# A change to a kernel

A Trainium2 kernel in raw Bass. Each change is traced through the code before it is run; then its result is given, and at the end why.

## The inputs

From the reference program:

~~~python
kernel_name = 'mk_prb_d1_jaxref_r4_0ad9c4'
_drawn_inputs = setup_inputs
def setup_inputs(seed: int=0):
    np.random.seed(seed)
    _w = jnp.asarray
    def _L0_attn_setup():
        import jax, jax.numpy as jnp
        import numpy as np
        NUM_HEADS = 16
        PHI = 1.6180339887
        STRIDE = 4
        LOCAL = 8
        def _strided_allowed(S):
            i = jnp.arange(S)[:, None]
            j = jnp.arange(S)[None, :]
            return (j % STRIDE == 0) | (jnp.abs(i - j) <= LOCAL)
        key = jax.random.key(seed)
        ks = jax.random.split(key, 6)
        B, S, H = (2, 512, 256)
        scale = H ** (-0.5)
        x = jax.random.normal(ks[0], (B, S, H), jnp.float32)
        q_w = jax.random.normal(ks[1], (H, H), jnp.float32) * scale
        k_w = jax.random.normal(ks[2], (H, H), jnp.float32) * scale
        v_w = jax.random.normal(ks[3], (H, H), jnp.float32) * scale
        o_w = jax.random.normal(ks[4], (H, H), jnp.float32) * scale
        o_b = jax.random.normal(ks[5], (H,), jnp.float32) * 0.01
        unity_scale = jnp.asarray(PHI, jnp.float32)
        return {'x': x, 'q_w': q_w, 'k_w': k_w, 'v_w': v_w, 'o_w': o_w, 'o_b': o_b, 'unity_scale': unity_scale}
    _L0_attn_in = _L0_attn_setup()
    def _L0_ffn_setup():
        import jax, jax.numpy as jnp
        import numpy as np
        FP8_MAX = 448.0
        key = jax.random.key(seed)
        k_x, k_w, k_b = jax.random.split(key, 3)
        B, S, IN, OUT = (4, 2048, 256, 256)
        x = jax.random.normal(k_x, (B, S, IN), dtype=jnp.float32)
        w_fp32 = jax.random.normal(k_w, (OUT, IN), dtype=jnp.float32)
        weight_fp8 = w_fp32.astype(jnp.float8_e4m3fn).astype(jnp.float32)
        bias = jax.random.normal(k_b, (OUT,), dtype=jnp.float32)
        input_scale = jnp.ones((1,), dtype=jnp.float32)
        weight_scale = jnp.ones((1,), dtype=jnp.float32)
        return {'x': x, 'weight_fp8': weight_fp8, 'bias': bias, 'input_scale': input_scale, 'weight_scale': weight_scale}
    _L0_ffn_in = _L0_ffn_setup()
    _d = {'L0_attn_x': _L0_attn_in['x'], 'L0_attn_q_w': _L0_attn_in['q_w'], 'L0_attn_k_w': _L0_attn_in['k_w'], 'L0_attn_v_w': _L0_attn_in['v_w'], 'L0_attn_o_w': _L0_attn_in['o_w'], 'L0_attn_o_b': _L0_attn_in['o_b'], 'L0_attn_unity_scale': _L0_attn_in['unity_scale'], 'L0_ffn_weight_fp8': _L0_ffn_in['weight_fp8'], 'L0_ffn_bias': _L0_ffn_in['bias'], 'L0_ffn_input_scale': _L0_ffn_in['input_scale'], 'L0_ffn_weight_scale': _L0_ffn_in['weight_scale']}
    _x0 = _d['L0_attn_x']
    _d['L0_attn_x'] = jax.random.normal(jax.random.fold_in(jax.random.key(seed), 1), (4, 2048, 256), dtype=_x0.dtype)
    del _x0
    return _d
def setup_inputs(seed=0):
    import zlib
    import numpy as np
    out = dict(_drawn_inputs(seed))
    spreads = {}
    factors = {'L0_attn_q_w': 8.0,
     'L0_attn_k_w': 8.0,
     'L0_attn_v_w': 8.0,
     'L0_attn_o_w': 8.0,
     'L0_attn_o_b': 200.0,
     'L0_ffn_bias': 3.561}
    for name, (base, spread) in spreads.items():
        noise = np.random.default_rng([zlib.crc32(name.encode()), seed]).standard_normal(out[name].shape)
        drawn = base * np.exp(spread * noise) if base else spread * noise
        out[name] = jnp.asarray(drawn.astype(out[name].dtype))
    for name, factor in factors.items():
        out[name] = (out[name] * factor).astype(out[name].dtype)
    return out
~~~

## The kernel

This version passes the check below. Parts that the changes do not touch are left out, as marked.

~~~python
from contextlib import ExitStack
import concourse.bass as bass
from concourse import mybir
F32 = mybir.dt.float32
BF16 = mybir.dt.bfloat16
F16 = mybir.dt.float16
I32 = mybir.dt.int32
ALU = mybir.AluOpType
ACT = mybir.ActivationFunctionType
AX_X = mybir.AxisListType.X
B, S, H = 4, 2048, 256
NH, D = 16, 16
P = 128
KC = H // P
CH = 512
TT = CH // P
CPB = S // CH
G, HG = 4, 4
# ... lines 19 to 26 left out
KR = 6 * D
# ... lines 28 to 32 left out
VW = 2 * D
# ... lines 34 to 47 left out
def load_k(eng, dram, k_op, loaded, it, rows=range(len(K_PARTS))):
    for i in rows:
        to = k_op[i * D:(i + 1) * D].rearrange("r (h s) -> r h s", h=HG)
        src = dram["qk"][1][K_PARTS[i], it].rearrange("(r h) s -> r h s", h=HG)
        eng.dma_start(to[:, :, 0:NS], src[:, :, 0:NS]).then_inc(loaded, 16)
        eng.dma_start(to[:, :, NS + WPAD:WPAD + S], src[:, :, NS:]).then_inc(loaded, 16)
def load_q(eng, dram, q_op, loaded, it, queries, slot):
    for i, part in enumerate(Q_PARTS):
        eng.dma_start(q_op[i * D:(i + 1) * D, slot],
                      dram["qk"][0][part, it].rearrange("(r h) s -> r h s", h=HG)[:, :, queries * CH:(queries + 1) * CH]
                      ).then_inc(loaded, 16)
def part_project(nc, io, dram, keep, ctx):
    with ExitStack() as memory:
        def sb(name, shape, dt=F32):
            return memory.enter_context(nc.sbuf_tensor(name, shape, dt))
        def sem(name):
            return ctx.enter_context(nc.semaphore(name))
        ps = memory.enter_context(nc.psum_tensor("ps_project", [P, 8, CH], F32))
        ps_q, ps_t, ps_k, ps_v = (ps[:, 2 * i:2 * i + 2, :] for i in range(4))
# ... lines 67 to 81 left out
        xnT = sb("xnT", [P, 2, KC, CH])
        qk_parts = sb("qk_parts", [P, 2, 2, PARTS, KC, CH], BF16)
        rest = sb("rest", [P, 2, KC, CH])
        v_sb = sb("v_sb", [P, 2, TT, NH, VW])
        quant = sb("quant", [P, KC, CH])
        power = sb("power", [P, KC, CH])
        y8 = sb("y8", [P, 2, KC, CH], F16)
# ... lines 89 to 101 left out
        pads_set = sem("pads_set")
# ... lines 103 to 135 left out
        zeros = spare[0:NIT, -LOCAL * HG * VW // 2:]
# ... lines 137 to 141 left out
        def by_stride(keys):
            ns = CH // STRIDE
            return keys[:, :, 0:ns], keys[:, :, ns:].rearrange("p i (g r) -> p i g r", r=STRIDE - 1)
        def sync_project(sp):
# ... lines 146 to 156 left out
            sp.dma_start(keep["k_op"][KR:P], io["near_k"].bitcast(BF16)).then_inc(keep["bands_loaded"], 16)
            for slot in range(QSLOTS):
                sp.dma_start(keep["q_op"][KR:P, slot], io["near_q"].bitcast(BF16)[:, slot * CH:(slot + 1) * CH].unsqueeze(1)
                             .broadcast_to([P - KR, HG, CH])).then_inc(keep["bands_loaded"], 16)
            sp.dma_start(keep["wo"][:], io["o_w"].rearrange("(k p) f -> p k f", p=P)).then_inc(rest_loaded, 16)
            sp.wait_ge(zeros_set, 1)
            for edge in (0, LOCAL + S):
                for half_edge in range(2):
                    rows = slice(edge + half_edge * LOCAL // 2, edge + (half_edge + 1) * LOCAL // 2)
                    sp.dma_start(dram["v"][:, rows, :].rearrange("i t w -> i (t w)"), zeros).then_inc(pads_stored, 16)
            def body(j, n):
# ... lines 168 to 177 left out
                ns = CH // STRIDE
                for w, part in ((0, 0), (0, 1), (1, 0), (0, 2), (1, 1), (None, None), (1, 2)):
                    if w is None:
                        sp.wait_ge(v_copied, c + 1)
                        for t in range(TT):
                            row = LOCAL + cq * CH + t * P
                            sp.dma_start(dram["v"][bass.ds(b4, G), row:row + P, :].rearrange("g p w -> p g w"),
                                         v_sb[:, k, t].rearrange("p (g h) w -> p g (h w)", g=G)).then_inc(v_stored[k], 16)
                        continue
                    sp.wait_ge((hi_ready, mid_ready, lo_ready)[part], 2 * c + w + 1)
                    spans = [(cq * ns, 0, ns), (NS + cq * (CH - ns), ns, CH)] if w else [(cq * CH, 0, CH)]
                    pairs = dram["qk"][w][part].rearrange("(m u) r s -> m (u r) s", u=2)
# ... lines 190 to 193 left out
                if isinstance(c, int) and c == B * CPB - CPB:
                    for par in range(2):
                        sp.wait_ge(qk_stored[par], 16 * 9 * half(j, n))
                    load_k(sp, dram, keep["k_op"], keep["k_loaded"][0], 0)
                if isinstance(c, int) and B * CPB - CPB <= c < B * CPB - CPB + 3:
                    first = c - (B * CPB - CPB)
                    load_q(sp, dram, keep["q_op"], keep["q_loaded"][first], 0, first, first)
            chunks(sp, body)
            sp.wait_ge(pads_stored, 16 * 4)
        def gpsimd_project(pool):
            nc.gpsimd.memset(zeros, 0.0).then_inc(zeros_set, 1)
            heads_k = keep["k_op"][0:KR].rearrange("r (h s) -> r h s", h=HG)
            nc.gpsimd.memset(heads_k[:, :, NS:NS + WPAD], 0.0).then_inc(pads_set, 1)
            nc.gpsimd.memset(heads_k[:, :, WPAD + S:], 0.0).then_inc(pads_set, 1)
            nc.gpsimd.memset(v_sb[:, 0, :, :, D:VW], 1.0).then_inc(v_set, 1)
            nc.gpsimd.memset(v_sb[:, 1, :, :, D:VW], 1.0).then_inc(v_set, 1)
# ... lines 210 to 228 left out
        def scalar_project(act):
# ... lines 230 to 234 left out
            def body(j, n):
# ... lines 236 to 263 left out
                if main:
# ... lines 265 to 276 left out
                    nc.scalar.activation(
                        v_sb[:, k].rearrange("p t h w -> p (t h) w")[:, :, 0:D],
                        ps_v.rearrange("p a (t w) -> p (a t) w", w=D), ACT.Copy).then_inc(v_copied, 1)
# ... lines 280 to 286 left out
        def vector_project(dve):
# ... lines 288 to 304 left out
            def variance(j, n):
# ... lines 306 to 308 left out
                done = 7 * c
                if isinstance(c, int):
                    dve.wait_ge(stat, done + 1)
# ... lines 312 to 314 left out
                dve.wait_ge(stat, done + 2)
                nc.vector.tensor_scalar(var[:], mv[:, :, 1], EPS, None, ALU.add).then_inc(var_ready, 1)
            def deviation(j, n):
# ... lines 318 to 320 left out
                done = 7 * c
                dve.wait_ge(dev_ready, c + 1)
                nc.vector.reciprocal(newton[:, 0], dev[:]).then_inc(stat, 1)
                dve.wait_ge(stat, done + 3)
                nc.vector.tensor_tensor(newton[:, 1], newton[:, 0], newton[:, 0], ALU.mult).then_inc(stat, 1)
                dve.wait_ge(stat, done + 4)
                nc.vector.tensor_tensor(newton[:, 2], newton[:, 1], var[:], ALU.mult).then_inc(stat, 1)
                dve.wait_ge(stat, done + 5)
                nc.vector.tensor_scalar(newton[:, 1], newton[:, 2], -0.5, 1.5, ALU.mult, ALU.add).then_inc(stat, 1)
                dve.wait_ge(stat, done + 6)
                nc.vector.tensor_tensor(rstd[:], newton[:, 1], newton[:, 0], ALU.mult).then_inc(stat, 1)
            def normalise(j, n):
# ... lines 333 to 335 left out
                done = 7 * c
                dve.wait_ge(stat, done + 7)
# ... lines 338 to 408 left out
            nc.vector.tensor_scalar(unity[:, 2:3], unity[:, 1:2], 0.5 * D ** -0.5, 0.5 * D ** -0.5, ALU.mult,
# ... lines 410 to 445 left out
                    if not (isinstance(c, int) and c < 1):
                        pe.wait_ge(rest_ready, 2 * c)
                    if isinstance(c, int) and c == 0:
                        pe.wait_ge(wk_loaded, 16)
                    for m in range(KC):
                        for i in range(KC):
                            last = nc.tensor.matmul(ps_k[:, m], wk[:, i, m * P:(m + 1) * P], xnT[:, k, i],
                                                    start=(i == 0), stop=(i == KC - 1))
                    last.then_inc(k_ready, 1)
                    if not (isinstance(c, int) and c < 1):
                        pe.wait_ge(v_copied, c)
                    if isinstance(c, int) and c == 0:
                        pe.wait_ge(wv_loaded, 16)
                    for t in range(TT):
                        for i in range(KC):
                            last = nc.tensor.matmul(ps_v[:, t // 2, t % 2 * H:(t % 2 + 1) * H],
                                                    xnT[:, k, i, t * P:(t + 1) * P], wv[:, i],
                                                    start=(i == 0), stop=(i == KC - 1))
                    last.then_inc(v_ready, 1)
                    if isinstance(c, int) and c == 0:
                        pe.wait_ge(w8_ready, 1)
                    pe.wait_ge(y8_ready, c + 1)
                    if ahead:
                        pe.wait_ge(xnT_ready, c + 2)
                    else:
                        pe.wait_ge(base_ready, c)
                    for t in range(TT):
                        for i in range(KC):
                            for part in range(2):
                                last = nc.tensor.matmul(ps_f[:, t // 2, t % 2 * H:(t % 2 + 1) * H],
                                                        y8[:, k, i, t * P:(t + 1) * P], w8_parts[:, part, i],
                                                        start=(i == 0 and part == 0),
                                                        stop=(i == KC - 1 and part == 1))
                    last.then_inc(f_ready, 1)
            chunks(pe, body)
        done = dict(f_ready=f_ready, lo_ready=lo_ready, mid_ready=mid_ready, rest_ready=rest_ready, v_copied=v_copied,
                    base_ready=base_ready, bias_ready=bias_ready, masks_ready=masks_ready, rest_loaded=rest_loaded,
                    qk_stored=qk_stored, v_stored=v_stored, pads_set=pads_set)
        return done, (sync_project, gpsimd_project, scalar_project, vector_project, tensor_project)
ROUNDS = NS // P + 1
# ... lines 486 to 507 stand in the diff
            if (-1 <= s and s + 1 < STEPS if kind == ("negmax",) else 0 <= s < STEPS)]
def part_attend(nc, io, dram, keep, out, ctx, done):
    class Step:
        def __init__(self, j, n):
            self.j, self.n = j, n
        def at(self, d=0):
            return 2 * CPB * self.j + self.n + d
        def exists(self, d=0):
            return not isinstance(self.at(d), int) or 0 <= self.at(d) < STEPS
        def queries(self, d=0):
            return (self.n + d) % CPB
        def slot(self, d=0):
            return (self.n + d) % QSLOTS
        def iteration(self, d=0):
            return 2 * self.j + (self.n + d) // CPB
        def parity(self, d=0):
            return (self.n + d) // CPB % 2
        def half_iteration(self, d=0):
            return self.j + (self.n + d) // CPB // 2
        def entries(self):
            return entries(self.n)
        def begun(self, d=0):
            if isinstance(self.at(d), int):
                return sum(len(entries(s)) for s in range(FIRST, self.at(d)))
            return ENTRIES * self.at(d) + 1
        def entry(self, kind, d=0):
            return self.begun(d) + entries(self.n + d).index(kind) + 1
# ... lines 535 to 541 stand in the diff
    def sb(name, shape, dt=F32):
        return ctx.enter_context(nc.sbuf_tensor(name, shape, dt))
    def sem(name):
        return ctx.enter_context(nc.semaphore(name))
    ps = ctx.enter_context(nc.psum_tensor("ps_attend", [P, 8, CH], F32))
    ps_s = [ps[:, i] for i in (2, 3, 6)]
    ps_u = [ps[:, i] for i in (0, 1, 4, 5)]
    ps_o = ps[:, 7]
    q_op = keep["q_op"]
    k_op = [keep["k_op"], sb("k_op1", [P, HG * SK], BF16)]
    v_op = [sb(f"v_op{i}", [P, NS // P + S // P, HG * VW]) for i in range(2)]
    probs = sb("probs", [P, ROUNDS, HG, CH])
    out_rows = sb("out_rows", [P, OUTS, CH])
    peak_far = sb("peak_far", [P, HG, TT])
    peak_near = sb("peak_near", [P, HG, TT])
    peak = sb("peak", [P, 2, HG, TT])
    peak_rest = sb("peak_rest", [P, HG, TT])
    negmax = sb("negmax", [P, 2, PARTS, HG, TT], BF16)
    negmax_rows = sb("negmax_rows", [PARTS * HG * TT, 2, P], BF16)
    sums = sb("sums", [P, HG * CH // P])
    shares = sb("shares", [P, HG * CH // P])
    share_rows = sb("share_rows", [P, CH])
    pads_set = done["pads_set"]
    q_loaded = keep["q_loaded"]
    k_loaded = keep["k_loaded"]
    v_loaded = [sem(f"v_loaded{i}") for i in range(2)]
    s_ready = sem("s_ready")
    s_used = sem("s_used")
    pv_done = sem("pv_done")
    out_copied = sem("out_copied")
    u_ready = sem("u_ready")
    u_used = sem("u_used")
    peak_ready = sem("peak_ready")
    peak_chain = sem("peak_chain")
    negmax_ready = sem("negmax_ready")
    negmax_loaded = sem("negmax_loaded")
    sums_loaded = sem("sums_loaded")
    shares_ready = sem("shares_ready")
    shares_stored = sem("shares_stored")
    shares_loaded = sem("shares_loaded")
    attn_ready = sem("attn_ready")
    attn_stored = [sem(f"attn_stored{i}") for i in range(OUTS)]
    heads_loaded = [sem(f"heads_loaded{i}") for i in range(CPB)]
    y_ready = sem("y_ready")
    bias_added = sem("bias_added")
    total_ready = sem("total_ready")
    out_stored = sem("out_stored")
    heads = q_op[:].bitcast(F32).rearrange("p n (i h) q -> p n i (h q)", i=KC)
    ps_y = [ps[:, 2 * i:2 * i + 2] for i in range(CPB)]
    last_y = [ps[:, i] for i in (6, 7, 0, 1)]
    base = keep["base"].rearrange("p (c t) f -> p c (t f)", t=TT)
    out_tiles = out.rearrange("b (c t p) f -> (b c) p t f", t=TT, p=P)
    def load_heads(eng, b, n, i):
        rows = dram["attn"][bass.ds(b * G + 2 * i, 2), :, n * CH:(n + 1) * CH]
        eng.dma_start(heads[:, n, i], rows.rearrange("g r s -> (g r) s")).then_inc(heads_loaded[n], 16)
    def window(h, tile):
        return h * SK + NS + WSTEP * tile
    def gpsimd_attend(pool):
        pool.wait_ge(done["base_ready"], B * CPB)
        heads_k = k_op[1][0:KR].rearrange("r (h s) -> r h s", h=HG)
        nc.gpsimd.memset(heads_k[:, :, NS:NS + WPAD], 0.0).then_inc(pads_set, 1)
        nc.gpsimd.memset(heads_k[:, :, WPAD + S:], 0.0).then_inc(pads_set, 1)
        def add_bias(c):
            rows = base[:, c].rearrange("p (t f) -> p t f", t=TT)
            nc.gpsimd.tensor_tensor(rows, rows, keep["bias"][:].unsqueeze(1).broadcast_to([P, TT, H]),
                                    ALU.add).then_inc(bias_added, 1)
        def body(st):
            if st.exists(-3):
                rows = out_rows[:, (st.n - 3) % OUTS]
# ... lines 611 to 621 stand in the diff
                pool.wait_ge(peak_chain, done + 2)
                nc.gpsimd.tensor_copy(parts[:, 1], peak_rest[:]).then_inc(peak_chain, 1)
                pool.wait_ge(peak_chain, done + 3)
                nc.gpsimd.tensor_tensor(parts[:, 2], peak_rest[:], parts[:, 1],
                                        ALU.subtract).then_inc(negmax_ready, 1)
            if st.exists() and st.n % G == 1:
                add_bias(st.n // G)
        unrolled(body)
    def sync_attend(sp):
        def load_v(it, par, windows=range(-1, STRIDE - 1)):
            v = dram["v"][it]
            for r in windows:
                if r < 0:
                    to, src = v_op[par][:, 0:NS // P, :], v[LOCAL:LOCAL + S, :].rearrange(
                        "(c p r) w -> r p c w", p=P, r=STRIDE)[0]
                else:
                    to = v_op[par][r:WIN:STRIDE - 1, NS // P:, :]
                    src = bass.AP(tensor=v.tensor, offset=v.offset + (1 + r) * HG * VW,
                                  ap=[[STRIDE * HG * VW, WIN // 3], [P * HG * VW, S // P], [1, HG * VW]])
                sp.dma_start(to, src).then_inc(v_loaded[par], 16)
        sp.wait_ge(done["base_ready"], B * CPB)
        sp.wait_ge(done["mid_ready"], 2 * B * CPB)
        sp.wait_ge(done["v_copied"], B * CPB)
        for k in range(2):
            sp.wait_ge(done["qk_stored"][k], 16 * 9 * B * CPB // 2)
            sp.wait_ge(done["v_stored"][k], 16 * TT * B * CPB // 2)
        load_v(0, 0)
        sp.dma_start(k_op[1][KR:P], io["near_k"].bitcast(BF16)).then_inc(keep["bands_loaded"], 16)
        def load_piece(st, piece):
            place, it, par = st.queries(), st.iteration(CPB), st.parity(CPB)
            if not st.exists() or not st.exists(CPB - place):
                return
            if place < 2:
                n = 2 * place + piece
                rows = range(n * len(K_PARTS) // 4, (n + 1) * len(K_PARTS) // 4)
                load_k(sp, dram, k_op[par], k_loaded[par], it, rows)
            else:
                if st.n >= CPB and place == 2 and piece == 0:
                    sp.wait_ge(pv_done, ROUNDS * st.at(-2))
                r = 2 * (place - 2) + piece - 1
                load_v(it, par, range(r, r + 1))
        def body(st):
            if st.n >= 1:
                sp.wait_ge(s_ready, st.begun())
            if st.exists(-2):
                sp.wait_ge(shares_ready, st.at(-1))
                if st.exists(-3):
                    sp.wait_ge(shares_loaded, 16 * st.at(-2))
                sp.dma_start(dram["shares"].rearrange("h (p w) -> (h p) w", w=HG * CH // P), shares[:]
                             ).then_inc(shares_stored, 16)
            if st.n < 0:
                pass
            elif st.exists(3):
                load_q(sp, dram, q_op, q_loaded[st.slot(3)], st.iteration(3), st.queries(3), st.slot(3))
            elif st.at(3) < STEPS + CPB:
                if st.at(3) == STEPS:
                    for k in range(OUTS):
                        sp.wait_ge(attn_stored[k], 16 * HG * len(range(k, G * CPB, OUTS)))
                for i in range(KC):
                    load_heads(sp, 0, st.slot(3), i)
            load_piece(st, 0)
            if st.exists(-3):
                sp.wait_ge(attn_ready, st.at(-2))
            if st.exists(-2):
                sp.wait_ge(shares_stored, 16 * st.at(-1))
                sp.dma_start(share_rows[:], dram["shares"].unsqueeze(1).broadcast_to([HG, VW, CH])
                             ).then_inc(shares_loaded, 16)
            if st.exists(-3):
                cols = slice(st.queries(-3) * CH, (st.queries(-3) + 1) * CH)
                for h in range(HG):
                    sp.dma_start(dram["attn"][st.iteration(-3), h * D:(h + 1) * D, cols],
                                 out_rows[h * VW:h * VW + D, (st.n - 3) % OUTS]
                                 ).then_inc(attn_stored[(st.n - 3) % OUTS], 16)
            load_piece(st, 1)
        unrolled(body)
        totals = keep["base"].rearrange("p (c t) f -> p c t f", t=TT)
        with sp.Fori(0, B * CPB - 1) as c:
            sp.wait_ge(total_ready, c + 1)
            sp.dma_start(out_tiles[c], totals[:, c]).then_inc(out_stored, 16)
        for t in range(TT):
            sp.wait_ge(total_ready, B * CPB + t)
            sp.dma_start(out_tiles[B * CPB - 1, :, t], totals[:, B * CPB - 1, t]).then_inc(out_stored, 16)
        sp.wait_ge(out_stored, 16 * (B * CPB - 1 + TT))
    def scalar_attend(act):
        def copy_out(st):
            rows = out_rows[:, (st.n - 1) % OUTS]
            act.wait_ge(pv_done, ROUNDS * st.at())
            if st.exists(-1 - OUTS):
                act.wait_ge(attn_stored[(st.n - 1) % OUTS], 16 * HG * ((st.n - 1) // OUTS))
            nc.scalar.activation(rows, ps_o, ACT.Copy).then_inc(out_copied, 1)
        def move_sums(st):
            act.wait_ge(out_copied, st.at())
            if st.exists(-2):
                act.wait_ge(shares_ready, st.at(-1))
            act.dma_start(sums[:], out_rows[D::VW, (st.n - 1) % OUTS].rearrange("h (p w) -> h p w", w=HG * CH // P)
                          ).then_inc(sums_loaded, 16)
        def move_negmax(st):
            act.wait_ge(s_used, st.entry(("negmax",)))
            act.dma_start(q_op[KM:P, st.slot(1)].rearrange("a h (t q) -> a (h t) q", q=P),
                          negmax_rows[:, st.n % 2]).then_inc(negmax_loaded, 16)
        def body(st):
            todo = st.entries()
            for kind in todo:
                act.wait_ge(s_ready, st.entry(kind))
                if kind[0] == "negmax":
                    if st.n >= 1:
                        act.wait_ge(negmax_loaded, 16 * st.at())
                    ins = nc.scalar.activation(negmax_rows[:, st.n % 2],
                                               ps_s[st.bank(kind)][0:PARTS * HG * TT, 0:P], ACT.Copy)
                elif kind[0] == "far":
                    r, h = kind[1:]
                    if h == 0 and st.n >= 1:
                        act.wait_ge(pv_done, ROUNDS * st.at(-1) + r + 1)
                    ins = nc.scalar.activation(probs[:, r, h], ps_s[st.bank(kind)], ACT.Exp)
                else:
                    h = kind[1]
                    if h == 0 and st.n >= 1:
                        act.wait_ge(pv_done, ROUNDS * st.at())
                    ins = nc.scalar.activation(probs[0:WIN, ROUNDS - 1, h], ps_s[st.bank(kind)][0:WIN], ACT.Exp)
                ins.then_inc(s_used, 1)
                if kind == COPY_AFTER and st.n >= 1:
                    copy_out(st)
                if kind == MOVE_AFTER and st.n >= 1:
                    move_sums(st)
                if ("negmax",) in todo:
                    if kind == LOAD_AFTER or st.n == -1:
                        move_negmax(st)
            if st.n == STEPS:
                copy_out(st)
                move_sums(st)
        act.wait_ge(keep["bands_loaded"], 16 * (QSLOTS + 1))
        act.wait_ge(done["base_ready"], B * CPB)
        for k in range(2):
            act.wait_ge(done["qk_stored"][k], 16 * 9 * B * CPB // 2)
            act.wait_ge(done["v_stored"][k], 16 * TT * B * CPB // 2)
        unrolled(body)
        for k in range(OUTS):
            act.wait_ge(attn_stored[k], 16 * HG * len(range(k, (B - 1) * G * CPB, OUTS)))
        with act.Fori(1, B - 1) as j:
            for n in range(CPB):
                act.wait_ge(y_ready, CPB * j + n - CPB + 1)
                for i in range(KC):
                    load_heads(act, j, n, i)
        for n in range(CPB):
            act.wait_ge(y_ready, (B - 2) * CPB + n + 1)
            if n == 0:
                for k in range(OUTS):
                    act.wait_ge(attn_stored[k], 16 * HG * len(range(k, STEPS, OUTS)))
            for i in range(KC):
                load_heads(act, B - 1, n, i)
    def vector_attend(dve):
        def body(st):
            def turn_sums():
                dve.wait_ge(sums_loaded, 16 * st.at())
# ... lines 776 to 790 stand in the diff
                else:
                    tile = kind[1]
                    ins = nc.vector.tensor_reduce(peak_near[:, :, tile],
# ... lines 794 to 804 stand in the diff
            c = CPB * j + n
            dve.wait_ge(y_ready, c + 1)
            nc.vector.tensor_tensor(base[:, c], ps_y[n].rearrange("p a f -> p (a f)"), base[:, c],
                                    ALU.add).then_inc(total_ready, 1)
        with dve.Fori(0, B - 1) as j:
            for n in range(CPB):
                total(j, n)
        for n in range(CPB - 1):
            total(B - 1, n)
        for t in range(TT):
            rows = keep["base"][:, B * S // P - TT + t]
            dve.wait_ge(y_ready, B * CPB + t)
            nc.vector.tensor_tensor(rows, last_y[t][:, 0:H], rows, ALU.add).then_inc(total_ready, 1)
    def tensor_attend(pe):
        def score(st, kind):
            q, k, bank = q_op[:, st.slot()], k_op[st.parity()], ps_s[st.bank(kind)]
            if st.n == -1:
                pe.wait_ge(done["base_ready"], B * CPB)
                pe.wait_ge(done["v_copied"], B * CPB)
            if kind == ("far", 0, 0):
                pe.wait_ge(negmax_loaded, 16 * st.at(1))
            if not (st.n <= 0 and st.entry(kind) <= S_BANKS):
                pe.wait_ge(s_used, st.entry(kind) - S_BANKS)
            if kind[0] == "negmax":
                pe.wait_ge(negmax_ready, st.at(2))
                parts = negmax[:, (st.n + 1) % 2].rearrange("p a h t -> p (a h t)")
                ins = nc.tensor.matmul(bank[0:PARTS * HG * TT, 0:P], parts, keep["ident_bf"][:], start=True, stop=True)
            elif kind[0] == "far":
                r, h = kind[1:]
                ins = nc.tensor.matmul(bank, k[:, h * SK + r * P:h * SK + (r + 1) * P], q[:, h],
                                       start=True, stop=True)
            else:
                h = kind[1]
                for t in range(TT):
                    at = window(h, st.queries() * TT + t)
                    ins = nc.tensor.matmul(bank[0:WIN, t * P:(t + 1) * P], k[:, at:at + WIN],
                                           q[:, h, t * P:(t + 1) * P], start=True, stop=True)
# ... lines 842 to 864 stand in the diff
        def weigh(st, d, r):
            v = v_op[st.parity(d)]
            if r == 0:
                if st.queries(d) == 0:
                    pe.wait_ge(v_loaded[st.parity(d)], 64 * (st.half_iteration(d) + 1))
                if st.n + d >= 1:
                    pe.wait_ge(out_copied, st.at(d))
            if r < ROUNDS - 1:
                pe.wait_ge(s_used, st.entry(("far", r, HG - 1), d))
                for h in range(HG):
                    ins = nc.tensor.matmul(ps_o[h * VW:(h + 1) * VW], v[:, r, h * VW:(h + 1) * VW], probs[:, r, h],
                                           start=(r == 0), stop=False)
            else:
                pe.wait_ge(s_used, st.entry(("near", HG - 1), d))
                for t in range(TT):
                    tile = NS // P + st.queries(d) * TT + t
                    for h in range(HG):
                        ins = nc.tensor.matmul(ps_o[h * VW:(h + 1) * VW, t * P:(t + 1) * P],
                                               v[0:WIN, tile, h * VW:(h + 1) * VW],
                                               probs[0:WIN, r, h, t * P:(t + 1) * P],
                                               start=False, stop=(t == TT - 1))
# ... lines 886 to 896 stand in the diff
            def near(h):
                if st.exists():
                    score(st, ("near", h))
            def maxima():
                if ("negmax",) in st.entries():
                    score(st, ("negmax",))
            def weigh_last(r):
                if st.exists(-1):
                    weigh(st, -1, r)
            def weigh_own(r):
                if st.exists():
# ... lines 908 to 957 stand in the diff
            if not (isinstance(c, int) and c < CPB):
                pe.wait_ge(total_ready, c - CPB + 1)
            elif n == 0:
                pe.wait_ge(s_used, ENTRIES * STEPS)
                pe.wait_ge(u_used, len(MAXIMA) * STEPS)
                pe.wait_ge(out_copied, STEPS)
            for t in range(TT):
                for i in range(KC):
                    last = nc.tensor.matmul(ps_y[n][:, t // 2, t % 2 * H:(t % 2 + 1) * H],
                                            heads[:, n, i, t * P:(t + 1) * P], keep["wo"][:, i],
                                            start=(i == 0), stop=(i == KC - 1))
            last.then_inc(y_ready, 1)
        pe.wait_ge(keep["bands_loaded"], 16 * (QSLOTS + 1))
        pe.wait_ge(pads_set, 2)
        pe.wait_ge(done["masks_ready"], 1)
        pe.wait_ge(done["rest_loaded"], 16)
        pe.wait_ge(done["rest_ready"], 2 * B * CPB)
        unrolled(body)
        for n in range(CPB):
            project(0, n)
        with pe.Fori(1, B - 1) as j:
            for n in range(CPB):
                project(j, n)
        for n in range(CPB - 1):
            project(B - 1, n)
        pe.wait_ge(heads_loaded[CPB - 1], 16 * KC * B)
        for t in range(TT):
            pe.wait_ge(total_ready, (B - 1) * CPB + (t >= 2))
            for i in range(KC):
                last = nc.tensor.matmul(last_y[t][:, 0:H], heads[:, CPB - 1, i, t * P:(t + 1) * P],
                                        keep["wo"][:, i], start=(i == 0), stop=(i == KC - 1))
            last.then_inc(y_ready, 1)
    return sync_attend, gpsimd_attend, scalar_attend, vector_attend, tensor_attend
def build(nc, io, out):
    dram = {
        "qk": [nc.dram_tensor(f"{n}_parts_dram", [PARTS, NIT, HG * D, S], BF16).ap() for n in "qk"],
        "v": nc.dram_tensor("v_dram", [NIT, LOCAL + S + LOCAL, HG * VW], F32).ap(),
        "attn": nc.dram_tensor("attn_dram", [NIT, HG * D, S], F32).ap(),
        "shares": nc.dram_tensor("shares_dram", [HG, CH], F32).ap(),
    }
    with ExitStack() as ctx:
        def sb(name, shape, dt=F32):
            return ctx.enter_context(nc.sbuf_tensor(name, shape, dt))
        keep = {
# ... lines 1002 to 1005 left out
            "q_op": sb("q_op", [P, QSLOTS, HG, CH], BF16),
            "k_op": sb("k_op0", [P, HG * SK], BF16),
            "q_loaded": [ctx.enter_context(nc.semaphore(f"q_loaded{i}")) for i in range(QSLOTS)],
            "k_loaded": [ctx.enter_context(nc.semaphore(f"k_loaded{i}")) for i in range(2)],
            "bands_loaded": ctx.enter_context(nc.semaphore("bands_loaded")),
            "wo": sb("wo", [P, KC, H]),
        }
        done, project = part_project(nc, io, dram, keep, ctx)
        attend = part_attend(nc, io, dram, keep, out, ctx, done)
# ... lines 1015 to 1035 left out
def kernel(L0_attn_x, L0_attn_q_w, L0_attn_k_w, L0_attn_v_w, L0_attn_o_w, L0_attn_o_b, L0_attn_unity_scale,
# ... lines 1037 to 1051 left out
    def columns(w):
        w = np.asarray(w).reshape(H, KC, G // KC, HG, D)
# ... lines 1054 to 1071 left out
    io = {n: nc.dram_tensor(f"in_{n}", a.shape, mybir.dt.from_np(a.dtype), kind="ExternalInput").ap()
          for n, a in arrays.items()}
    out = nc.dram_tensor("out", [B, S, H], F32, kind="ExternalOutput").ap()
# ... lines 1075 to 1077 left out
~~~

## The check

Each version is built for the chip and then run in the instruction-level simulator with its race detector on. The run must end, and the outputs must be finite and agree with the reference within bounds. A version can fail by a data race, a semaphore race, a deadlock, NaN or inf, wrong values, a read of memory that it has not written, or a refusal by the build. The simulator fills memory that was never written with NaN and refuses most reads of bytes that still belong to an earlier tile.

## Change 1, to the kernel above

~~~diff
--- before.py
+++ after.py
@@ -486,22 +486,23 @@
 ENTRIES = ROUNDS * HG + 1
 S_BANKS, U_BANKS = 3, 4
 OUTS = 3
+AHEAD = 10
 TURN = 17
 FIRST, LAST = -2, STEPS + 2
 SCORES = (
-    ("far", 0, 0), ("far", 0, 1), ("negmax",), ("far", 0, 2), ("far", 0, 3),
-    ("far", 1, 0), ("far", 1, 1), ("far", 1, 2), ("far", 1, 3), ("far", 2, 0),
-    ("near", 0), ("far", 2, 1), ("far", 2, 2), ("near", 1), ("far", 2, 3),
-    ("far", 3, 0), ("far", 3, 1), ("far", 3, 2), ("far", 3, 3), ("near", 2),
-    ("near", 3),
+    ("far", 0, 0), ("far", 0, 1), ("far", 0, 2), ("far", 0, 3), ("far", 1, 0),
+    ("far", 1, 1), ("near", 0), ("near", 1), ("far", 1, 2), ("near", 2),
+    ("far", 1, 3), ("far", 2, 0), ("far", 2, 1), ("negmax",), ("far", 2, 2),
+    ("near", 3), ("far", 2, 3), ("far", 3, 0), ("far", 3, 1), ("far", 3, 2),
+    ("far", 3, 3),
 )
 COPY_AFTER, MOVE_AFTER = ("far", 1, 1), ("far", 1, 2)
 LOAD_AFTER = SCORES[SCORES.index(("negmax",)) + 1]
 MAXIMA = (
-    ("far", 0, 0), ("far", 0, 1), ("far", 0, 2), ("near", 0), ("far", 0, 3),
-    ("far", 1, 0), ("near", 1), ("far", 1, 1), ("far", 1, 2), ("far", 1, 3),
+    ("far", 0, 0), ("far", 0, 1), ("far", 0, 2), ("far", 0, 3), ("far", 1, 0),
+    ("near", 0), ("far", 1, 1), ("far", 1, 2), ("near", 1), ("far", 1, 3),
     ("near", 2), ("far", 2, 0), ("far", 2, 1), ("far", 2, 2), ("far", 2, 3),
-    ("far", 3, 0), ("far", 3, 1), ("near", 3), ("far", 3, 2), ("far", 3, 3),
+    ("far", 3, 0), ("near", 3), ("far", 3, 1), ("far", 3, 2), ("far", 3, 3),
 )
 def entries(s):
     return [kind for kind in SCORES
@@ -535,7 +536,7 @@
         def bank(self, kind):
             return (self.entry(kind) - 1) % S_BANKS
         def units(self):
-            return len(MAXIMA) * self.at(2)
+            return len(MAXIMA) * self.at(2) - AHEAD
     def unrolled(body):
         for n in range(FIRST, LAST + 1):
             body(Step(0, n))
@@ -611,11 +612,11 @@
                 pool.wait_ge(negmax_ready, min(st.at(1), STEPS))
                 pool.wait_ge(shares_loaded, 16 * st.at(-2))
                 nc.gpsimd.tensor_tensor(rows, rows, share_rows[:], ALU.mult).then_inc(attn_ready, 1)
-            if st.exists(2):
+            if st.exists(1):
                 if st.exists(-3):
                     pool.wait_ge(attn_ready, st.at(-2))
-                pool.wait_ge(peak_ready, st.at(3))
-                done, parts, top = 3 * st.at(2), negmax[:, st.n % 2], peak[:, st.n % 2]
+                pool.wait_ge(peak_ready, st.at(2))
+                done, parts, top = 3 * st.at(1), negmax[:, (st.n + 1) % 2], peak[:, (st.n + 1) % 2]
                 nc.gpsimd.tensor_copy(parts[:, 0], top).then_inc(peak_chain, 1)
                 pool.wait_ge(peak_chain, done + 1)
                 nc.gpsimd.tensor_tensor(peak_rest[:], top, parts[:, 0], ALU.subtract).then_inc(peak_chain, 1)
@@ -776,15 +777,25 @@
                 if st.exists(-2):
                     dve.wait_ge(shares_stored, 16 * st.at(-1))
                 nc.vector.reciprocal(shares[:], sums[:]).then_inc(shares_ready, 1)
+            def maximum():
+                dve.wait_ge(u_used, st.units() + AHEAD)
+                if st.exists(-1):
+                    dve.wait_ge(negmax_ready, st.at())
+                nc.vector.tensor_tensor(peak[:, (st.n + 1) % 2], peak_far[:], peak_near[:], ALU.max).then_inc(peak_ready, 1)
             if st.exists(-1) and not st.exists(2):
                 turn_sums()
-            if st.exists(2) and st.n > FIRST:
-                dve.wait_ge(peak_ready, st.at(2))
-            for i, kind in enumerate(MAXIMA if st.exists(2) else ()):
+            for i, kind in enumerate(MAXIMA):
+                if i == AHEAD and st.exists(1):
+                    maximum()
+                if not st.exists(1 if i < AHEAD else 2):
+                    continue
+                if i == AHEAD and st.exists(1):
+                    dve.wait_ge(peak_ready, st.at(2))
                 if i == TURN and st.exists(-1):
                     turn_sums()
-                dve.wait_ge(u_ready, st.units() + i + 1)
-                bank = ps_u[(st.units() + i) % U_BANKS]
+                n = st.units() + i
+                dve.wait_ge(u_ready, n + 1)
+                bank = ps_u[n % U_BANKS]
                 if kind[0] == "far":
                     tile, h = kind[1:]
                     ins = nc.vector.tensor_reduce(peak_far[:, h, tile:tile + 1], bank, AX_X, ALU.max)
@@ -794,11 +805,6 @@
                                                   bank[:, 0:HG * WIN].rearrange("p (h w) -> p h w", h=HG),
                                                   AX_X, ALU.max)
                 ins.then_inc(u_used, 1)
-            if st.exists(2):
-                dve.wait_ge(u_used, st.units() + len(MAXIMA))
-                if st.n >= FIRST + 2:
-                    dve.wait_ge(negmax_ready, st.at(1))
-                nc.vector.tensor_tensor(peak[:, st.n % 2], peak_far[:], peak_near[:], ALU.max).then_inc(peak_ready, 1)
         unrolled(body)
         dve.wait_ge(bias_added, B * CPB)
         def total(j, n):
@@ -842,23 +848,27 @@
             ins.then_inc(s_ready, 1)
         def unit(st, kind):
             i = MAXIMA.index(kind)
-            tile, q, k, bank = kind[1], q_op[:, st.slot(2)], k_op[st.parity(2)], ps_u[(st.units() + i) % U_BANKS]
+            d = 1 if i < AHEAD else 2
+            if not st.exists(d):
+                return
+            n = st.units() + i
+            tile, q, k, bank = kind[1], q_op[:, st.slot(d)], k_op[st.parity(d)], ps_u[n % U_BANKS]
             cols = slice(tile * P, (tile + 1) * P)
-            if i == 0:
+            if i == AHEAD:
                 pe.wait_ge(q_loaded[st.slot(2)], 16 * len(Q_PARTS) * (st.iteration(2) + 1))
                 if st.queries(2) == 0:
                     pe.wait_ge(k_loaded[st.parity(2)], 16 * 2 * len(K_PARTS) * (st.half_iteration(2) + 1))
                 if st.n == CPB - 2:
                     pe.wait_ge(keep["bands_loaded"], 16 * (QSLOTS + 2))
                     pe.wait_ge(pads_set, 4)
-            if i >= U_BANKS or st.n > FIRST:
-                pe.wait_ge(u_used, st.units() + i - U_BANKS + 1)
+            if n >= U_BANKS:
+                pe.wait_ge(u_used, n - U_BANKS + 1)
             if kind[0] == "far":
                 h = kind[2]
                 ins = nc.tensor.matmul(bank, q[0:KR, h, cols], k[0:KR, h * SK:h * SK + NS], start=True, stop=True)
             else:
                 for h in range(HG):
-                    at = window(h, st.queries(2) * TT + tile)
+                    at = window(h, st.queries(d) * TT + tile)
                     ins = nc.tensor.matmul(bank[:, h * WIN:(h + 1) * WIN], q[0:KM, h, cols], k[0:KM, at:at + WIN],
                                            start=True, stop=True)
             ins.then_inc(u_ready, 1)
@@ -886,11 +896,9 @@
             ins.then_inc(pv_done, 1)
         def body(st):
             def far_unit(tile, h):
-                if st.exists(2):
-                    unit(st, ("far", tile, h))
+                unit(st, ("far", tile, h))
             def near_unit(tile):
-                if st.exists(2):
-                    unit(st, ("near", tile))
+                unit(st, ("near", tile))
             def far(r, h):
                 if st.exists():
                     score(st, ("far", r, h))
@@ -908,50 +916,50 @@
                     weigh(st, 0, r)
             far_unit(0, 0)
             far_unit(0, 1)
+            far(0, 0)
             far_unit(0, 2)
-            far(0, 0)
-            near_unit(0)
             far(0, 1)
+            far_unit(0, 3)
             weigh_last(3)
-            maxima()
-            far_unit(0, 3)
             far(0, 2)
             far_unit(1, 0)
+            near_unit(0)
             far(0, 3)
-            near_unit(1)
             far(1, 0)
             far_unit(1, 1)
             far(1, 1)
+            far_unit(1, 2)
             weigh_last(4)
-            far_unit(1, 2)
+            near_unit(1)
+            near(0)
+            far_unit(1, 3)
+            near(1)
             far(1, 2)
-            far_unit(1, 3)
-            far(1, 3)
             near_unit(2)
             far_unit(2, 0)
+            far_unit(2, 1)
+            near(2)
+            far_unit(2, 2)
+            far(1, 3)
+            weigh_own(0)
             far(2, 0)
-            far_unit(2, 1)
-            near(0)
-            far_unit(2, 2)
+            far_unit(2, 3)
             far(2, 1)
-            weigh_own(0)
+            far_unit(3, 0)
+            maxima()
+            near_unit(3)
+            far(2, 2)
+            far_unit(3, 1)
+            far_unit(3, 2)
+            near(3)
+            far(2, 3)
             weigh_own(1)
-            far(2, 2)
-            far_unit(2, 3)
-            near(1)
-            far_unit(3, 0)
-            far_unit(3, 1)
-            far(2, 3)
-            near_unit(3)
-            far_unit(3, 2)
             far(3, 0)
             far(3, 1)
-            far_unit(3, 3)
             far(3, 2)
             weigh_own(2)
+            far_unit(3, 3)
             far(3, 3)
-            near(2)
-            near(3)
         def project(j, n):
             c = CPB * j + n
             pe.wait_ge(heads_loaded[n], 16 * KC * (j + 1))
~~~

### Trace

1. The hunks, in order.
 - Constants: `AHEAD = 10` is added; `SCORES` and `MAXIMA` are reordered. `LOAD_AFTER` follows the entry behind negmax.
 - `units()` becomes `len(MAXIMA) * self.at(2) - AHEAD`. It indexes `u_ready`, `u_used` and the `ps_u` banks 0, 1, 4, 5.
 - gpsimd: the negmax split moves from `exists(2)` to `exists(1)`, touching `peak`, `negmax`, `peak_chain` and `negmax_ready`.
 - vector: `maximum()` is issued at i == AHEAD. Units 0..9 run under `exists(1)`, units 10..19 under `exists(2)`. The old tail is removed.
 - tensor `unit`: it picks d = 1 or 2 for `q_op`, `k_op` and the window. The load waits move to i == AHEAD.
 - tensor `body`: the units, scores and weighs are interleaved anew, and the `exists(2)` guards are dropped from `far_unit` and `near_unit`.

2. Order of lists against issue. The new `MAXIMA` is far 00, 01, 02, 03, 10, near 0, 11, 12, near 1, 13, near 2, 20, 21, 22, 23, 30, near 3, 31, 32, 33. The unit calls in the body come in that same order, so index 10 is near 2. The score calls run far 00, 01, 02, 03, 10, 11, near 0, near 1, 12, near 2, 13, 20, 21, negmax, 22, near 3, 23, 30, 31, 32, 33, which equals `SCORES`. Bank and count arithmetic therefore agree with issue order.

3. Unit counts. At n = -2, `units()` = -10; only i = 10..19 exist and give numbers 0..9. At n = -1, `units()` = 10, giving 10..29. At n = 20, `units()` = 430, giving 430..449. `unrolled` visits every n in Python, so all are concrete. The line for STEPS is left out; B * G * CPB = 64 fits `base` and the other counts, and what follows holds relative to STEPS. At n = 62, `units()` = 1270 and only i = 0..9 exist (target step 63), giving 1270..1279. The total of 1280 meets `len(MAXIMA) * STEPS` in `project`. The guard `n >= U_BANKS` with `u_used >= n - 3` protects each bank's earlier reader.

4. Are operands loaded before units read them? Target 0 starts at n = -2 with i = 10, where `q_loaded` and `k_loaded` are waited. Its units 0..9 come at n = -1, later on the same tensor queue. For target 4, `queries(2) == 0` at n = 2 reaches the k wait, the bands wait and `pads_set`, before near 2 is issued. The `load_q` at step n writes slot(n+3), last read by step n-1, and is held by `s_ready >= begun()`. Units of step n read slots n+1 and n+2, so they do not meet it. The negmax rows go to `q_op[KM:P]` while units read only `0:KM` or `0:KR`. Closed.

5. Could `peak_far` be overwritten while `maximum()` reads it? At step n, `maximum()` waits `u_used >= units() + 10` = 20(n+2), exactly all reduces of target n+1. Before unit 10 of target n+2, `dve.wait_ge(peak_ready, st.at(2))` waits for n+2, and the first maximum at n = -1 makes the count 1 = at(2). The wait `negmax_ready >= n` protects the `peak` half last used by target n-1. These close by their counts.

6. gpsimd: at n = -1, `done` = 0, `peak_ready >= 1`, half 0. The final split at n = 62 yields `negmax_ready` = 64, meeting `min(st.at(1), STEPS)`. The negmax half being overwritten was read by the tensor matmul at step n-2. The chain through `u_ready`, the reduces and `peak_ready` orders it, since the Trainium skill says matmuls complete in program order. On tensor, `maxima()` at step n waits `negmax_ready >= n+2`; units 0..9 of that step are issued earlier. No cycle there.

7. Scores and weighs at a middle step, n = 20. near 0 on scalar waits `pv_done >= 100`. `weigh_last(4)` of step 19 is the 100th and is issued before near 0. `weigh_own(0)` waits `out_copied >= 20`, produced after far 1,1, which is already issued. `turn_sums` comes at i = 17 and waits `sums_loaded >= 320`, which follows far 1,2 on scalar. The tensor engine issues far 1,2 before unit 10, with vector already free to drain units 0..9. Fine in the middle.

8. Last steps of vector. The unchanged lines `if st.exists(-1) and not st.exists(2): turn_sums()` stand ahead of the loop. At n = 62, `exists(-1)` holds (61) and `exists(2)` does not (64 is not < 64). So `turn_sums()` runs first. Formerly no unit belonged to that step; now units 1270..1279 do. Does `turn_sums()` depend on them?
 - It begins with `dve.wait_ge(sums_loaded, 16 * st.at())` = 992. `move_sums` increments once per step from n = 1, so the 62nd DMA is issued by scalar at step 62, after `MOVE_AFTER = ("far", 1, 2)`.
 - Scalar gets there only with `s_ready` for far 1,2 of step 62, and also after `copy_out`, which waits `pv_done >= 310`, i.e. `weigh_last(4)` of step 62.
 - Tensor at step 62 issues far_unit 00, 01, 02, 03 (numbers 1270..1273). Number 1273 needs `u_used >= 1270`, which vector reached at the end of step 61. Next comes `far_unit(1, 0)`, number 1274, with `pe.wait_ge(u_used, 1271)`.
 - The 1271st `u_used` is vector's reduce i = 0 of step 62, behind the blocked `turn_sums()`.
 - `far_unit(1, 0)` precedes `weigh_last(4)` and `far(1, 2)` in the body, so neither is issued.
 The cycle is closed: vector waits on scalar's DMA, scalar on tensor, tensor on vector.

9. Could another producer break it? `u_used` is incremented only by `ins.then_inc(u_used, 1)` in this vector loop, and `sums_loaded` only by `move_sums`. Four unit banks allow four units ahead, not the ten of this step. The queue order of vector puts `turn_sums()` first on every schedule. At n = 63 and later there are no units, so the early call would be harmless there; n = 62 alone is hit.

10. Forecast. Counts, buffers and list orders agree up to step 61, and no earlier race or bad value shows in the printed lines. At step 62 the early `turn_sums()` sits before the ten reduces, some of which tensor needs in order to reach far 1,2. That wait cannot be met on any schedule, so a deadlock is expected near the end of the attention phase.

Verdict before the run: it deadlocks (chance of passing: 3 in 100).

### Result

The version deadlocked.

~~~text
DeadlockException: Deadlock detected!
simulate(): machine quiescent with 45 timeline(s) still parked — deadlock:
  core 0 I-10733: parked on SemWait { wait: SyncWait { sync_type: semaphore, id: 165, ant_name: Some("sums_loaded"), wait_mode: sem_ge_imm, wait_value: Some(992), wait_reg: None }, receive_overhead_ns: 11 }
  core 0 I-1958: parked on SemWait { wait: SyncWait { sync_type: semaphore, id: 155, ant_name: Some("s_ready"), wait_mode: sem_ge_imm, wait_value: Some(1324), wait_reg: None }, receive_overhead_ns: 0 }
  core 0 I-20672: parked on SemWait { wait: SyncWait { sync_type: semaphore, id: 160, ant_name: Some("u_used"), wait_mode: sem_ge_imm, wait_value: Some(1271), wait_reg: None }, receive_overhead_ns: 29 }
~~~

## Trying a fix

Step 8 found it: `sums_loaded` 992 is vector's early `turn_sums()` at n = 62, `u_used` 1271 is tensor's unit 1274, and `s_ready` 1324 is sync at step 63. The message prints three of 45 waits. The call must follow the ten reduces and `maximum()`.

~~~diff
--- before.py
+++ after.py
@@ -783,6 +783,4 @@
                     dve.wait_ge(negmax_ready, st.at())
                 nc.vector.tensor_tensor(peak[:, (st.n + 1) % 2], peak_far[:], peak_near[:], ALU.max).then_inc(peak_ready, 1)
-            if st.exists(-1) and not st.exists(2):
-                turn_sums()
             for i, kind in enumerate(MAXIMA):
                 if i == AHEAD and st.exists(1):
@@ -806,4 +804,6 @@
                                                   AX_X, ALU.max)
                 ins.then_inc(u_used, 1)
+            if st.exists(-1) and not st.exists(2):
+                turn_sums()
         unrolled(body)
         dve.wait_ge(bias_added, B * CPB)
~~~

At n = 62 the reduces now release the unit banks, so tensor reaches far 1,2 and scalar can move the sums. `maximum()` also comes first, giving `peak_ready` 64 for the last negmax. Its own waits rest on earlier steps and these reduces. Steps 63 and 64 have an empty loop and stay as before, and each step still turns its sums once. The remaining risk is a fault in the tail or projection that the deadlock hid. Chance of passing: 92 in 100.

The patched version passed the check.

The run confirms the moved block under the simulator and its race detector; it was not run on a chip. The patch cures the fault and keeps all of the change. "The call must follow the ten reduces and `maximum()`" is too strong: unit 1279 waits for `u_used` 1276, so six reduces before the call suffice. The patch gives up only starting `turn_sums()` ahead of the last four reduces and `maximum()` at n = 62.

## Why change 1 failed

The deciding rule is from the code: each in-order queue stops at its unmet `wait_ge`, so a wait must not stand ahead of work on the same queue that its producer needs. In the kernel before the change the early call was safe: all units of a step needed `exists(2)`, so step 62 had none. The Trainium skill's page on debugging hangs lists unsatisfiable semaphore waits as a cause, so a chip would hang too (not run).

The trace in hindsight. The verdict was right. Step 8 decided it, and its 992, 1270, 1271 and 310 all recount. Step 9 correctly limits the failure to n = 62, since n = 63 has no units. STEPS = 64 in step 3 was inferred from a left-out line; the printed waits agree with it. Step 4 on `slot(n+3)` rests on QSLOTS, whose value is left out. The failing run could not settle the closures of steps 4 to 6 up to the last step. The patched version keeps the `AHEAD` split and all of its counts, moves only the `turn_sums()` block, and passed, which supports them for a whole run in the simulator.

To carry over. When work is pulled a step earlier under a wider existence guard, recheck every unchanged branch that assumed the narrower guard, and walk the last step where only the new work exists, listing what each in-order queue waits for before it.
